# A change to a kernel

A Trainium2 kernel in Tile for eight cores. Each change is traced through the code before it is run; then its result is given, and at the end why.

## The inputs

From the reference program:

~~~python
kernel_name = 'mk_seq_postln_d2_jaxref_r8_36e66a'
~~~

The reference program's inputs, by name, type and shape, before any split over the cores:

~~~text
L0_attn_x: bfloat16 [4, 512, 512]
L0_attn_Wqkv: bfloat16 [512, 384]
L0_attn_bqkv: bfloat16 [384]
L0_attn_Wo: bfloat16 [128, 512]
L0_attn_bo: bfloat16 [512]
L0_ffn_gate_w: bfloat16 [2048, 512]
L0_ffn_gate_scale: bfloat16 [2048, 1]
L0_ffn_up_w: bfloat16 [2048, 512]
L0_ffn_up_scale: bfloat16 [2048, 1]
L0_ffn_down_w: bfloat16 [512, 2048]
L0_ffn_down_scale: bfloat16 [512, 1]
L1_attn_Wqkv: bfloat16 [512, 384]
L1_attn_bqkv: bfloat16 [384]
L1_attn_Wo: bfloat16 [128, 512]
L1_attn_bo: bfloat16 [512]
L1_ffn_w1: bfloat16 [1376, 512]
L1_ffn_w2: bfloat16 [1376, 512]
L1_ffn_w3: bfloat16 [512, 1376]
~~~

## The kernel

This version passes the check below.

~~~python
import math
import concourse.bass as bass
from concourse import mybir
from concourse.libnrt import PhysicalAddress, get_dma_mask_from_physical, logical_to_physical_core_id
from concourse.masks import make_identity
A = mybir.AluOpType
AF = mybir.ActivationFunctionType
AX = mybir.AxisListType
BF = mybir.dt.bfloat16
F32 = mybir.dt.float32
I16 = mybir.dt.int16
I32 = mybir.dt.int32
EIGHT = ("core_a", "core_b", "hbm")
NF4 = [-1.0, -0.6961928009986877, -0.5250730514526367, -0.39491748809814453, -0.28444138169288635,
       -0.18477343022823334, -0.09105003625154495, 0.0, 0.07958029955625534, 0.16093020141124725,
       0.24611230194568634, 0.33791524171829224, 0.44070982933044434, 0.5626170039176941,
       0.7229568362236023, 1.0]
BOUNDS = [(a + b) * 0.5 for a, b in zip(NF4[:-1], NF4[1:])]
NSCALE = 32766.0
def _bf(v):
    import numpy as np
    u = np.array([v], np.float32).view(np.uint32).astype(np.uint64)
    u = ((u + 0x7FFF + ((u >> 16) & 1)) >> 16) << 16
    return float(u.astype(np.uint32).view(np.float32)[0])
def _chain(codes):
    steps, acc = [], 0.0
    for c in codes:
        d = _bf(_bf(c) - acc)
        steps.append(d)
        acc = _bf(acc + d)
    return steps
def input_shard_spec():
    return {
        "L0_attn_x": (("core_a", "core_b"), None, None),
        "L0_ffn_gate_w": (EIGHT, None),
        "L0_ffn_gate_scale": (EIGHT, None),
        "L0_ffn_up_w": (EIGHT, None),
        "L0_ffn_up_scale": (EIGHT, None),
        "L0_ffn_down_w": (None, EIGHT),
        "L1_ffn_w1": (None, EIGHT),
        "L1_ffn_w2": (None, EIGHT),
        "L1_ffn_w3": (EIGHT, None),
    }
def kernel(tc, ins, outs):
    nc = tc.nc
    E = mybir.EngineType
    with tc.sbuf_pool(name="cst", bufs=1) as cp, tc.sbuf_pool(name="wk", bufs=2) as wk, tc.sbuf_pool(name="hp", bufs=1) as hp, \
            tc.psum_pool(name="ps", bufs=2) as ps, \
            tc.manual_schedule(engines={E.PE, E.Activation, E.DVE, E.Pool, E.SP}):
        _body(tc, nc, ins, outs, cp, wk, hp, ps)
def _body(tc, nc, ins, outs, cp, wk, hp, ps):
    V, S, P, T = nc.vector, nc.scalar, nc.gpsimd, nc.tensor
    out = outs[0][:, :, :].rearrange("b s d -> (b s) d")
    G = [list(range(8))]
    SC = 1.0 / math.sqrt(128.0)
    def ct(shape, dt, name):
        return cp.tile(shape, dt, name=name)
    def bank(tag, dt=F32):
        return ps.tile([128, 512] if dt == F32 else [128, 1024], dt, name=tag, tag=tag)
    xa = ct([128, 4, 512], BF, "xa")
    x_d = ins["L0_attn_x"][0, :, :].rearrange("(h p j) c -> p h (j c)", h=2, p=128, j=2)
    xv = xa[:].rearrange("p (h j) c -> p h (j c)", h=2)
    gud = ct([128, 3, 1024], BF, "gud")
    gw = gud[:, 0, :].rearrange("p (a b) -> p a b", a=2)
    uw = gud[:, 1, :].rearrange("p (a b) -> p a b", a=2)
    dw = gud[:, 2, :].rearrange("p (a b) -> p a b", a=4)
    wqkv = [ct([128, 4, 384], BF, f"wqkv{l}") for l in range(2)]
    wo = [ct([128, 512], BF, f"wo{l}") for l in range(2)]
    bqkv = [ct([128, 3], BF, f"bqkv{l}") for l in range(2)]
    bob = [ct([128, 512], BF, f"bob{l}") for l in range(2)]
    gsc = ct([128, 3, 4], BF, "gsc")
    nf = ct([128, 33, 64], BF, "nf")
    part = ct([128, 4], F32, "part")
    pall = [ct([128, 8, 2], F32, f"pall{h}") for h in range(2)]
    wz = ct([128, 128], BF, "wz")
    V.memset(wz[:], 0.0)
    def warm(n, tag="o"):
        pt = bank(tag)
        for _ in range(n):
            T.matmul(pt[:], lhsT=wz[:], rhs=wz[:].unsqueeze(1).to_broadcast([128, 4, 128]), start=True, stop=True)
    zero = ct([128, 1], F32, "zero")
    junk = ct([128, 1], BF, "junk")
    guT = [ct([128, 2, 4, 128], BF, f"guT{j}") for j in range(2)]
    guA = [ct([128, 8, 2, 4, 128], BF, f"guA{j}") for j in range(2)]
    dT = ct([128, 2, 512], BF, "dT")
    dA = ct([128, 8, 2, 512], BF, "dA")
    w12A = ct([128, 8, 1376], BF, "w12A")
    w3A = ct([128, 8, 11, 64], BF, "w3A")
    kv = ct([128, 512], BF, "kv")
    kvr = ct([128, 512], BF, "kvr")
    yo = [ct([128, 512], BF, f"yo{i}") for i in range(2)]
    g0 = guA[0][:].rearrange("p r m c h -> p (r m c h)")
    yA = [g0[:, 4096 * i:4096 * (i + 1)].rearrange("p (r d) -> p r d", r=8) for i in range(2)]
    shared = [*pall, guA[0], guA[1], dA, w12A, w3A, kvr]
    with tc.collective(replica_groups=G, shared_outs=[t[:] for t in shared], sems=13) as cc:
        P.memset(nf[:, 10:11, :], 0.0)
        P.memset(nf[:, 21:22, :], 0.0)
        P.memset(nf[:, 32:33, :], 0.0)
        P.memset(gsc[:, 0:2, 2:4], 0.0)
        w3T = ct([128, 11, 64], BF, "w3T")
        P.memset(w3T[96:128, 10, :], 0.0)
        mhalf = ct([128, 1], F32, "mhalf")
        P.memset(mhalf[:], -0.5)
        ident = ct([128, 128], BF, "ident")
        make_identity(nc, ident[:])
        ones = ct([128, 128], F32, "ones")
        P.memset(ones[:], 1.0)
        V.memset(zero[:], 0.0)
        V.memset(part[:, 3:4], 0.0)
        bqf = [ct([128, 3], F32, f"bqf{l}") for l in range(2)]
        sp = ct([128, 3, 4], F32, "sp")
        sn = ct([128, 3, 4], F32, "sn")
        def load_wqkv(l):
            nc.sync.dma_start(out=wqkv[l][:], in_=ins[f"L{l}_attn_Wqkv"][:, :].rearrange("(k p) f -> p k f", p=128))
        def load_wo(l):
            nc.sync.dma_start(out=wo[l][:], in_=ins[f"L{l}_attn_Wo"][:, :])
            nc.sync.dma_start(out=bob[l][:], in_=ins[f"L{l}_attn_bo"][:].unsqueeze(0).to_broadcast([128, 512]))
        def load_b(l, eng):
            with nc.allow_non_contiguous_dma(reason="small bias"):
                eng.dma_start(out=bqkv[l][:], in_=ins[f"L{l}_attn_bqkv"][:].rearrange("(k p) -> p k", p=128))
        nc.sync.dma_start(out=gw[:], in_=ins["L0_ffn_gate_w"][:, :].rearrange("(j p) d -> p j d", p=128))
        nc.sync.dma_start(out=uw[:], in_=ins["L0_ffn_up_w"][:, :].rearrange("(j p) d -> p j d", p=128))
        sp_pid = nc.sync.partition_id()
        half = sp_pid % 2
        nc.sync.dma_start(out=xv[:, 0:1, :], in_=x_d[:, bass.ds(half, 1), :])
        nc.sync.dma_start(out=xv[:, 1:2, :], in_=x_d[:, bass.ds(1 - half, 1), :])
        load_wqkv(0)
        nc.sync.dma_start(out=dw[:], in_=ins["L0_ffn_down_w"][:, :].rearrange("(b p) h -> p b h", p=128))
        with nc.allow_non_contiguous_dma(reason="small scales"):
            S.dma_start(out=gsc[:, 0, 0:2], in_=ins["L0_ffn_gate_scale"][:, :].rearrange("(j p) o -> p (j o)", p=128))
            S.dma_start(out=gsc[:, 1, 0:2], in_=ins["L0_ffn_up_scale"][:, :].rearrange("(j p) o -> p (j o)", p=128))
            S.dma_start(out=gsc[:, 2, 0:4], in_=ins["L0_ffn_down_scale"][:, :].rearrange("(j p) o -> p (j o)", p=128))
        load_b(0, S)
        load_wo(0)
        for w, key in ((0, "L1_ffn_w1"), (1, "L1_ffn_w2")):
            src = ins[key][:, :]
            nc.sync.dma_start(out=nf[:, 11 * w:11 * w + 10, :], in_=src[0:1280, :].rearrange("(p t) d -> p t d", t=10))
            nc.sync.dma_start(out=nf[0:96, 11 * w + 10, :], in_=src[1280:1376, :])
        w3f = ins["L1_ffn_w3"][:, :].rearrange("(pr two) h -> pr (two h)", two=2)
        for g in range(4):
            n = min(704, 2752 - 704 * g)
            nc.sync.dma_start(out=nf[32 * g:32 * g + 32, 22:33, :].rearrange("p a b -> p (a b)")[:, 0:n],
                              in_=w3f[:, 704 * g:704 * g + n])
        load_b(1, nc.sync)
        load_wqkv(1)
        load_wo(1)
        def evac_bias(dst, src, bias, eng):
            if eng == "s":
                S.activation(out=dst, in_=src, func=AF.Identity, bias=bias)
            else:
                V.tensor_scalar(out=dst, in0=src, scalar1=bias, scalar2=None, op0=A.add)
        def copy(dst, src, eng):
            if eng == "s":
                S.activation(out=dst, in_=src, func=AF.Copy)
            else:
                V.tensor_copy(dst, src)
        sems = list(cc.sems)
        def bcast(dst, src, rep, sizes=None):
            s = sems.pop(0)
            inc = cc.remote_dma_broadcast_einops(dst, src, remote_sem=s, repeat=rep, sizes=sizes)
            cc.wait_inc(s, inc, acquire=[dst])
        def peer(arm, rank):
            phys = logical_to_physical_core_id(arm.logical - arm.logical % 8 + rank, arm.node_id_4)
            return PhysicalAddress.from_phys(phys, node_id=arm.node_id_4), get_dma_mask_from_physical(arm.pa.phys, phys)
        def pair_swap(dst, src):
            s = sems.pop(0)
            for arm in tc.SwitchCoreId([mybir.EngineType.Pool]):
                pa, mask = peer(arm, arm.logical % 8 ^ 1)
                cc.remote_dma(dst, src, remote_sem=s, pid=pa.pnc, routing_id=pa.rid, dma_engine_mask=mask)
                cc.wait_inc(s, mask.bit_count(), acquire=[dst])
        def gather(dst, src):
            halves = [(range(1, 4), sems.pop(0)), (range(4, 8), sems.pop(0))]
            for arm in tc.SwitchCoreId([mybir.EngineType.Pool]):
                me = arm.logical % 8
                for ranks, s in halves:
                    if me in ranks:
                        pa, mask = peer(arm, 0)
                        cc.remote_dma(dst[:, me, :], src, remote_sem=s, pid=pa.pnc, routing_id=pa.rid, dma_engine_mask=mask)
                    if not me:
                        n = sum(peer(arm, r)[1].bit_count() for r in ranks)
                        cc.wait_inc(s, n, acquire=[dst[:, ranks[0]:ranks[-1] + 1, :]])
        am = ct([128, 33], F32, "am")
        rv = ct([128, 33], F32, "rv")
        actq, finals = [], []
        def fillA(n):
            for _ in range(n):
                if actq:
                    actq.pop(0)()
        def absmax(c):
            s = slice(11 * c, 11 * c + 11)
            V.tensor_reduce(out=am[:, s], in_=nf[:, s, :], axis=AX.X, op=A.max, apply_absolute_value=True)
            V.tensor_scalar(out=rv[:, s], in0=am[:, s], scalar1=1e-30, scalar2=1.0 / NSCALE, op0=A.max, op1=A.mult)
            V.reciprocal(rv[:, s], rv[:, s])
        nis, done = {}, [0, 0, 0]
        def scale_in(c):
            nis[c] = wk.tile([128, 704], I16, name="ni")
            def one(t):
                S.activation(out=nis[c][:, t * 64:(t + 1) * 64], in_=nf[:, 11 * c + t, :], func=AF.Copy, scale=rv[:, 11 * c + t:11 * c + t + 1])
                done[c] += 1
            actq.extend([lambda t=t: one(t) for t in range(11)])
        def nf4():
            while done[0] < 11:
                fillA(1)
            absmax(1)
            scale_in(1)
            yield 1000
            ni = nis[0]
            neg = list(zip(range(6, -1, -1), _chain(NF4[6::-1])))
            pos = list(zip(range(7, 15), _chain(NF4[8:])))
            nacc = pacc = None
            for k in range(8):
                if k < 7:
                    i, d = neg[k]
                    t = wk.tile([128, 704], BF, name="nt", bufs=5)
                    V.tensor_scalar(out=t[:], in0=ni[:], scalar1=BOUNDS[i] * NSCALE, scalar2=d, op0=A.is_le, op1=A.mult)
                    if nacc is None:
                        nacc = t
                    else:
                        a2 = wk.tile([128, 704], BF, name="na")
                        (V if k < 2 else P).tensor_tensor(out=a2[:], in0=nacc[:], in1=t[:], op=A.add)
                        nacc = a2
                    yield 690 if 0 < k < 2 else 255
                i, d = pos[k]
                t = wk.tile([128, 704], BF, name="pa") if pacc is None else wk.tile([128, 704], BF, name="pt", bufs=1)
                V.tensor_scalar(out=t[:], in0=ni[:], scalar1=BOUNDS[i] * NSCALE, scalar2=d, op0=A.is_gt, op1=A.mult)
                if pacc is None:
                    pacc = t
                else:
                    a2 = wk.tile([128, 704], BF, name="pa")
                    V.tensor_tensor(out=a2[:], in0=pacc[:], in1=t[:], op=A.add)
                    pacc = a2
                yield 690
            sm = wk.tile([128, 704], BF, name="nsum", bufs=1)
            P.tensor_tensor(out=sm[:], in0=pacc[:], in1=nacc[:], op=A.add)
            def one(t):
                S.activation(out=wq[0][:, t, :], in_=sm[:, t * 64:(t + 1) * 64], func=AF.Copy, scale=am[:, t:t + 1])
            finals.append(lambda: actq.extend([lambda t=t: one(t) for t in range(11)]))
        masks = {1: [], 2: []}
        steps = [(i, d, A.is_le) for i, d in zip(range(6, -1, -1), _chain(NF4[6::-1]))]
        steps += [(i, d, A.is_gt) for i, d in zip(range(7, 15), _chain(NF4[8:]))]
        todo = {1: list(steps), 2: list(steps)}
        accs = {}
        def mask_steps(c):
            xTf, xaf, wqf = (a[:].rearrange("p a b -> p (a b)") for a in (xT, xa, wqkv[0]))
            gf = gud[:].rearrange("p a b -> p (a b)")
            slots = [gf[:, 704 * k:704 * (k + 1)] for k in range(4)]
            slots += [a[:, 704 * k:704 * (k + 1)] for a in (xTf, xaf, wqf) for k in range(2)]
            while done[c] < 11:
                fillA(1)
            while todo[c]:
                i, d, op = todo[c].pop(0)
                t = slots.pop(0) if slots else wk.tile([128, 704], BF, name="nt", bufs=5)[:]
                V.tensor_scalar(out=t, in0=nis[c][:], scalar1=BOUNDS[i] * NSCALE, scalar2=d, op0=op, op1=A.mult)
                masks[c].append(t)
                yield 255
        def accumulate(c, n):
            for _ in range(n):
                if c not in accs:
                    accs[c] = [bank("u"), bank("g"), 0]
                acc = accs[c]
                k = acc[2]
                acc[2] += 1
                t = masks[c].pop(0)
                T.matmul(acc[0][:], lhsT=ident[:], rhs=t[:, 0:512], start=k == 0, stop=k == 14)
                T.matmul(acc[1][:, 0:192], lhsT=ident[:], rhs=t[:, 512:704], start=k == 0, stop=k == 14)
        def scaled(c, h):
            a, b = ((0, 8), (8, 11))[h]
            V.tensor_tensor(out=wq[c][:, a:b, :], in0=blocks(accs[c][h][:, 0:(b - a) * 64]),
                            in1=am[:, 11 * c + a:11 * c + b].unsqueeze(2).to_broadcast([128, b - a, 64]), op=A.mult)
        wq = [ct([128, 11, 64], BF, f"wq{c}") for c in range(3)]
        w3q = wq[2]
        wT = {}
        def finish12(c, t0, n):
            if t0 == 0:
                wT[c] = wk.tile([64, 1376], BF, name="wT")
            pt = bank("tp", BF)
            cols = 0
            for t in range(t0, t0 + n):
                r = 128 if t < 10 else 96
                T.transpose(pt[0:64, cols:cols + r], wq[c][0:r, t, :], ident[0:r, 0:r])
                cols += r
            S.activation(out=wT[c][:, t0 * 128:t0 * 128 + cols], in_=pt[0:64, 0:cols], func=AF.Copy)
        def trans12(c):
            finish12(c, 0, 8)
            finish12(c, 8, 3)
        def send12(c):
            bcast(w12A[:, 4 * c:4 * c + 4, :], wT[c][:], "R (i q) f -> S (R q) i f", {"i": 4, "q": 16})
        def scatter3():
            wT[2] = w3o = wk.tile([64, 1376], BF, name="wT")
            w3qf = w3q[:].rearrange("p a b -> p (a b)")
            for g, f0, n, odd, h0 in ((0, 0, 704, 0, 0), (1, 0, 672, 0, 704), (1, 672, 32, 1, 0), (2, 0, 704, 1, 32), (3, 0, 640, 1, 736)):
                nc.sync.dma_start(out=w3o[odd:64:2, h0:h0 + n], in_=w3qf[32 * g:32 * g + 32, f0:f0 + n])
        def finish3():
            pt = bank("tp", BF)
            w3o = wT[2]
            w3p = w3o[:, 0:1280].rearrange("o (p t) -> o t p", t=10)
            for t in range(11):
                if t < 10:
                    T.transpose(pt[:, t * 64:(t + 1) * 64], w3p[:, t, :], ident[0:64, 0:64])
                else:
                    T.transpose(pt[0:96, t * 64:(t + 1) * 64], w3o[:, 1280:1376], ident[0:64, 0:64])
            S.activation(out=w3T[:, 0:10, :].rearrange("p a b -> p (a b)"), in_=pt[:, 0:640], func=AF.Copy)
            S.activation(out=w3T[0:96, 10, :], in_=pt[0:96, 640:704], func=AF.Copy)
            bcast(w3A[:].rearrange("p r t o -> p r (t o)"), w3T[:].rearrange("p t o -> p (t o)"), "R p f -> S p R f")
        def nf4_all():
            yield from nf4()
            yield from mask_steps(1)
        gen = nf4_all()
        gen2 = mask_steps(2)
        def ts3(n):
            for _ in range(n):
                next(gen2, None)
        def fill(budget):
            while budget > 0:
                c = next(gen, None)
                if c is None:
                    return
                budget -= c
        def blocks(t):
            return t.rearrange("p (a b) -> p a b", b=64)
        def flat(t):
            return t.rearrange("p a b -> p (a b)")
        scr = hp.tile([128, 1024], BF, name="da")
        S.activation(out=scr[:], in_=flat(gw[:]), func=AF.Abs, accum_out=part[:, 0:1])
        V.tensor_reduce(out=part[:, 1:2], in_=flat(uw[:]), axis=AX.X, op=A.add, apply_absolute_value=True)
        bcast(pall[0][:], part[:, 0:2], "R p k -> S p R k")
        V.tensor_copy(sp[:], gsc[:])
        V.tensor_scalar(out=sn[:], in0=gsc[:], scalar1=-1.0, scalar2=None, op0=A.mult)
        V.tensor_copy(bqf[0][:], bqkv[0][:])
        xT = ct([128, 4, 512], BF, "xT")
        warm(10)
        pts = [bank("tp", BF) for _ in range(2)]
        for h in range(2):
            for c in range(4):
                for k in range(2 * h, 2 * h + 2):
                    T.transpose(pts[c // 2][:, (c % 2) * 512 + k * 128: (c % 2) * 512 + (k + 1) * 128], xa[:, k, c * 128:(c + 1) * 128], ident[:])
            if h == 0:
                warm(3)
        for c in range(4):
            copy(xT[:, c, :], pts[c // 2][:, (c % 2) * 512:(c % 2 + 1) * 512], "vs"[c % 2])
        KT = ct([128, 512], BF, "KT0")
        QT = [ct([128, 256], BF, f"QT{l}") for l in range(2)]
        V0 = ct([128, 4, 128], BF, "V0")
        qp = bank("u")
        for c in range(4):
            T.matmul(qp[:, 0:256], lhsT=wqkv[0][:, c, 0:128], rhs=xT[:, c, 0:256], start=c == 0, stop=c == 3)
        red = ct([128, 4], F32, "red")
        thr = ct([128, 2, 3], F32, "thr")
        k7 = 0.7 / (2048.0 * 512.0)
        def thresholds(h, n):
            V.tensor_reduce(out=red[:, 2 * h:2 * h + 2], in_=pall[h][:].rearrange("p r k -> p k r"), axis=AX.X, op=A.add)
            tp = bank("o")
            T.matmul(tp[:, 0:n], lhsT=ones[:], rhs=red[:, 2 * h:2 * h + n], start=True, stop=True)
            V.tensor_scalar(out=thr[:, 0, 2 * h:2 * h + n], in0=tp[:, 0:n], scalar1=k7, scalar2=None, op0=A.mult)
            V.tensor_scalar(out=thr[:, 1, 2 * h:2 * h + n], in0=tp[:, 0:n], scalar1=-k7, scalar2=None, op0=A.mult)
        thresholds(0, 2)
        kp = bank("g")
        for c in range(4):
            T.matmul(kp[:], lhsT=wqkv[0][:, c, 128:256], rhs=xT[:, c, :], start=c == 0, stop=c == 3)
        def ternary(dst_p, dst_n, src, m, col):
            V.tensor_scalar(out=dst_p, in0=src, scalar1=thr[:, 0, m:m + 1], scalar2=sp[:, m, col:col + 1], op0=A.is_gt, op1=A.mult)
            V.tensor_scalar(out=dst_n, in0=src, scalar1=thr[:, 1, m:m + 1], scalar2=sn[:, m, col:col + 1], op0=A.is_lt, op1=A.mult)
        tern = {}
        def gu_tern(j, m):
            a = wk.tile([128, 512], BF, name="ta")
            b = wk.tile([128, 512], BF, name="tb")
            ternary(a[:], b[:], (gw, uw)[m][:, j, :], m, j)
            tern[j, m] = a, b
        def gu_trans(j, m):
            a, b = tern[j, m]
            pt = bank("tp")
            for c in range(4):
                T.matmul(pt[:, c * 128:(c + 1) * 128], lhsT=a[:, c * 128:(c + 1) * 128], rhs=ident[:], start=True, stop=False)
                T.matmul(pt[:, c * 128:(c + 1) * 128], lhsT=b[:, c * 128:(c + 1) * 128], rhs=ident[:], start=False, stop=True)
            S.activation(out=guT[j][:, m, :, :].rearrange("p a b -> p (a b)"), in_=pt[:], func=AF.Copy)
        def gu_send(j):
            bcast(guA[j][:].rearrange("p r m c h -> p r (m c h)"), guT[j][:].rearrange("p m c h -> p (m c h)"),
                  "R p f -> S p R f")
        da = hp.tile([128, 4, 256], BF, name="da")
        db = hp.tile([128, 4, 256], BF, name="db")
        def d_tern(b4):
            ternary(da[:, b4, :], db[:, b4, :], dw[:, b4, :], 2, b4)
        def d_trans():
            for j in range(2):
                pt = bank("tp")
                for b4 in range(4):
                    T.matmul(pt[:, b4 * 128:(b4 + 1) * 128], lhsT=da[:, b4, j * 128:(j + 1) * 128], rhs=ident[:], start=True, stop=False)
                    T.matmul(pt[:, b4 * 128:(b4 + 1) * 128], lhsT=db[:, b4, j * 128:(j + 1) * 128], rhs=ident[:], start=False, stop=True)
                S.activation(out=dT[:, j, :], in_=pt[:], func=AF.Copy)
            bcast(dA[:].rearrange("p r j o -> p r (j o)"), dT[:].rearrange("p j o -> p (j o)"), "R p f -> S p R f")
        def bias_row(l, tag):
            bp = bank(tag)
            T.matmul(bp[:], lhsT=bqkv[l][:, 2:3].to_broadcast([128, 128]), rhs=wo[l][:], start=True, stop=True)
            b = ct([128, 512], F32, f"bo{l}")
            V.tensor_tensor(out=b[:], in0=bp[:], in1=bob[l][:], op=A.add)
            return b
        def scores(l, i, keys):
            sc = bank("o")
            n = 512 // len(keys)
            for h, kh in enumerate(keys):
                T.matmul(sc[:, h * n:(h + 1) * n], lhsT=QT[l][:, i * 128:(i + 1) * 128], rhs=kh, start=True, stop=True)
            nm = wk.tile([128, 1], F32, name=f"nm{i}")
            mx = wk.tile([128, 1], F32, name=f"mx{i}")
            V.tensor_reduce(out=mx[:], in_=sc[:], axis=AX.X, op=A.max)
            V.tensor_scalar(out=nm[:], in0=mx[:], scalar1=-SC, scalar2=None, op0=A.mult)
            pr = hp.tile([128, 512], BF, name=f"pr{i}")
            sm = wk.tile([128, 1], F32, name=f"sm{i}")
            S.activation(out=pr[:], in_=sc[:], func=AF.Exp, bias=nm[:], scale=SC, accum_out=sm[:])
            return pr, sm
        def probsT(pr, i, eng):
            pt = bank("tp", BF)
            for k in range(4):
                T.transpose(pt[:, k * 128:(k + 1) * 128], pr[:, k * 128:(k + 1) * 128], ident[:])
            pT = hp.tile([128, 4, 128], BF, name=f"pT{i}")
            copy(pT[:].rearrange("p a b -> p (a b)"), pt[:, 0:512], eng)
            return pT
        def pv_wo(l, i, pT, vals, eng):
            op = bank("u")
            for k in range(4):
                T.matmul(op[:, 0:128], lhsT=vals(k), rhs=pT[:, k, :], start=k == 0, stop=k == 3)
            oT = wk.tile([128, 128], BF, name=f"oT{i}")
            copy(oT[:], op[:, 0:128], eng)
            wp = bank("g")
            T.matmul(wp[:], lhsT=oT[:], rhs=wo[l][:], start=True, stop=True)
            return wp
        def residual(wp, sm, xb, i):
            ri = wk.tile([128, 1], F32, name=f"ri{i}")
            V.reciprocal(ri[:], sm[:])
            y = hp.tile([128, 512], F32, name=f"y{i}")
            V.scalar_tensor_tensor(out=y[:], in0=wp[:], scalar=ri[:], in1=xb[:, i, :], op0=A.mult, op1=A.add)
            return y
        def layernorm(y, dst, i, view=lambda a: a, mid=lambda: None):
            st = wk.tile([128, 6], F32, name=f"st{i}")
            V.bn_stats(out=st[:], in_=y[:])
            mv = wk.tile([128, 2], F32, name=f"mv{i}")
            V.bn_aggr(out=mv[:], in_=st[:])
            ve = wk.tile([128, 1], F32, name=f"ve{i}")
            V.tensor_scalar(out=ve[:], in0=mv[:, 1:2], scalar1=1e-5, scalar2=None, op0=A.add)
            rs = wk.tile([128, 1], F32, name=f"rs{i}")
            P.tensor_tensor(out=rs[:], in0=ve[:], in1=mhalf[:], op=A.pow)
            mid()
            V.tensor_scalar(out=dst, in0=view(y[:]), scalar1=mv[:, 0:1], scalar2=rs[:], op0=A.subtract, op1=A.mult)
        def transposed(src, dst, i, eng):
            pt = bank("tp", BF)
            for c in range(4):
                T.transpose(pt[:, c * 128:(c + 1) * 128], src[:, c * 128:(c + 1) * 128], ident[:])
            copy(dst[:, :, i * 128:(i + 1) * 128], pt[:, 0:512].rearrange("p (a b) -> p a b", a=4), eng)
        def gate_up(tiles, gl, ul, xTt, hid, n0=0, nt=256, budget=0, na=0, after=lambda: None):
            gp, up = bank("g"), bank("u")
            rows = tiles[0][1]
            for dstp, wl in ((gp, gl), (up, ul)):
                for n, (t, _) in enumerate(tiles):
                    for c in range(4):
                        T.matmul(dstp[0:rows, n * nt:(n + 1) * nt], lhsT=wl(t, c, rows), rhs=xTt[:, c, n0:n0 + nt],
                                 start=c == 0, stop=c == 3)
            N = len(tiles) * nt
            sg = wk.tile([128, 512], BF, name="sg")
            S.activation(out=sg[0:rows, 0:N], in_=gp[0:rows, 0:N], func=AF.Silu)
            t = tiles[0][0]
            V.tensor_tensor(out=hid[0:rows, t:t + len(tiles), n0:n0 + nt], in0=up[0:rows, 0:N].rearrange("p (a b) -> p a b", b=nt),
                            in1=sg[0:rows, 0:N].rearrange("p (a b) -> p a b", b=nt), op=A.mult)
            after()
            fill(budget)
            fillA(na)
        evac_bias(QT[0][:], qp[:, 0:256], bqf[0][:, 0:1], "s")
        evac_bias(KT[:], kp[:], bqf[0][:, 1:2], "s")
        for m in range(2):
            gu_tern(0, m)
        bo0 = bias_row(0, "u")
        xb = hp.tile([128, 2, 512], F32, name="xb", tag="xb")
        for m in range(2):
            gu_trans(0, m)
        gu_send(0)
        scr2 = hp.tile([128, 1024], BF, name="db")
        S.activation(out=scr2[:], in_=flat(dw[:]), func=AF.Abs, accum_out=part[:, 2:3])
        pr0, sm0 = scores(0, 0, [KT[:]])
        pr1, sm1 = scores(0, 1, [KT[:]])
        for i in range(2):
            P.tensor_tensor(out=xb[:, i, :], in0=xa[:, i, :], in1=bo0[:], op=A.add)
        vp = bank("g")
        for k in range(4):
            for c in range(4):
                T.matmul(vp[:, k * 128:(k + 1) * 128], lhsT=xT[:, c, k * 128:(k + 1) * 128],
                         rhs=wqkv[0][:, c, 256:384], start=c == 0, stop=c == 3)
        V.tensor_copy(V0[:].rearrange("p a b -> p (a b)"), vp[:])
        pT0 = probsT(pr0, 0, "v")
        pT1 = probsT(pr1, 1, "s")
        warm(2, "g")
        wp0 = pv_wo(0, 0, pT0, lambda k: V0[:, k, :], "v")
        wp1 = pv_wo(0, 1, pT1, lambda k: V0[:, k, :], "s")
        S.activation(out=junk[:], in_=zero[:], func=AF.Silu)
        bcast(pall[1][:], part[:, 2:4], "R p k -> S p R k")
        x1 = ct([128, 2, 512], BF, "x1")
        x1T = hp.tile([128, 4, 256], BF, name="x1T", tag="xTt")
        y0 = residual(wp0, sm0, xb, 0)
        layernorm(y0, x1[:, 0, :], 0, mid=lambda: gu_tern(1, 0))
        warm(5)
        transposed(x1[:, 0, :], x1T, 0, "s")
        gu_trans(1, 0)
        thresholds(1, 1)
        y1 = residual(wp1, sm1, xb, 1)
        layernorm(y1, x1[:, 1, :], 1, mid=lambda: gu_tern(1, 1))
        absmax(0)
        scale_in(0)
        hid = hp.tile([128, 16, 256], BF, name="hid", tag="hid")
        budgets = [0, 0, 1300, 1500, 1500, 1500, 1500, 1500]
        def gu0(j, i, after=(lambda: None,) * 2):
            for t, f in zip((8 * j, 8 * j + 4), after):
                gate_up([(t + k, 128) for k in range(4)], lambda t, c, r: guA[t // 8][:, t % 8, 0, c, :],
                        lambda t, c, r: guA[t // 8][:, t % 8, 1, c, :], x1T, hid, n0=i * 128, nt=128, after=f,
                        budget=budgets.pop(0), na=5)
        def gu1_trans():
            gu_trans(1, 1)
            gu_send(1)
            transposed(x1[:, 1, :], x1T, 1, "s")
            for b4 in range(3):
                d_tern(b4)
        def d_rest():
            d_tern(3)
        gu0(0, 0, (gu1_trans, d_rest))
        gu0(0, 1)
        d_trans()
        gu0(1, 0)
        bo1 = bias_row(1, "o")
        gu0(1, 1)
        V.tensor_copy(bqf[1][:], bqkv[1][:])
        x2 = ct([128, 2, 512], BF, "x2")
        x2T = hp.tile([128, 4, 256], BF, name="x2T", tag="xTt")
        kvb = {}
        def down0(i):
            dp = bank("o")
            for t in range(16):
                T.matmul(dp[:], lhsT=hid[:, t, i * 128:(i + 1) * 128], rhs=dA[:, t % 8, t // 8, :], start=t == 0, stop=t == 15)
            return dp
        def ln2(dp, i):
            y = hp.tile([128, 512], F32, name=f"y{i}")
            V.tensor_tensor(out=y[:], in0=dp[:], in1=x1[:, i, :], op=A.add)
            layernorm(y, x2[:, i, :], i, mid=lambda: fill(500) if not i else ts3(3))
        def kv_proj(i, eng):
            s = slice(i * 128, (i + 1) * 128)
            kp = bank("g")
            for c in range(4):
                T.matmul(kp[:, 0:128], lhsT=wqkv[1][:, c, 128:256], rhs=x2T[:, c, s], start=c == 0, stop=c == 3)
            evac_bias(kv[:, s], kp[:, 0:128], bqf[1][:, 1:2], "s")
            vp = bank("u")
            for c in range(4):
                T.matmul(vp[:, 0:128], lhsT=x2T[:, c, s], rhs=wqkv[1][:, c, 256:384], start=c == 0, stop=c == 3)
            copy(kv[:, 256 + i * 128:384 + i * 128], vp[:, 0:128], eng)
        def q_proj(i):
            s = slice(i * 128, (i + 1) * 128)
            qp = bank("g")
            for c in range(4):
                T.matmul(qp[:, 0:128], lhsT=wqkv[1][:, c, 0:128], rhs=x2T[:, c, s], start=c == 0, stop=c == 3)
            evac_bias(QT[1][:, s], qp[:, 0:128], bqf[1][:, 0:1], "s")
        S.activation(out=junk[:], in_=zero[:], func=AF.Exp)
        dp0 = down0(0)
        fill(9000)
        while finals:
            finals.pop()()
        fillA(len(actq))
        absmax(2)
        ln2(dp0, 0)
        scale_in(2)
        dp1 = down0(1)
        trans12(0)
        transposed(x2[:, 0, :], x2T, 0, "s")
        kv_proj(0, "s")
        q_proj(0)
        fillA(len(actq))
        accumulate(1, 6)
        xb1 = hp.tile([128, 2, 512], F32, name="xb1", tag="xb")
        P.tensor_tensor(out=xb1[:, 0, :], in0=x2[:, 0, :], in1=bo1[:], op=A.add)
        ln2(dp1, 1)
        transposed(x2[:, 1, :], x2T, 1, "v")
        accumulate(1, 1)
        kv_proj(1, "v")
        pair_swap(kvr[:], kv[:])
        q_proj(1)
        accumulate(1, 8)
        send12(0)
        P.tensor_tensor(out=xb1[:, 1, :], in0=x2[:, 1, :], in1=bo1[:], op=A.add)
        ts3(5)
        keys = [kv[:, 0:256], kvr[:, 0:256]]
        vals = lambda k: (kv, kvr)[k // 2][:, 256 + (k % 2) * 128:384 + (k % 2) * 128]
        pr0, sm0 = scores(1, 0, keys)
        pr1, sm1 = scores(1, 1, keys)
        scaled(1, 0)
        pT0 = probsT(pr0, 0, "v")
        scaled(1, 1)
        pT1 = probsT(pr1, 1, "s")
        wp0 = pv_wo(1, 0, pT0, vals, "v")
        ts3(4)
        trans12(1)
        send12(1)
        wp1 = pv_wo(1, 1, pT1, vals, "s")
        S.activation(out=junk[:], in_=zero[:], func=AF.Silu)
        accumulate(2, 7)
        x3 = ct([128, 2, 4, 8, 16], BF, "x3")
        x3T = hp.tile([128, 4, 256], BF, name="x3T", tag="xTt")
        p3 = lambda a: a.rearrange("p (R j q) -> p R j q", R=8, j=4)
        hid1 = hp.tile([128, 11, 256], BF, name="hid1", tag="hid")
        y0 = residual(wp0, sm0, xb1, 0)
        layernorm(y0, x3[:, 0].rearrange("p j R q -> p R j q"), 0, p3, mid=lambda: ts3(3))
        accumulate(2, 5)
        transposed(x3[:, 0].rearrange("p j R q -> p (j R q)"), x3T, 0, "s")
        y1 = residual(wp1, sm1, xb1, 1)
        layernorm(y1, x3[:, 1].rearrange("p j R q -> p R j q"), 1, p3, mid=lambda: ts3(3))
        accumulate(2, 3)
        scaled(2, 0)
        scaled(2, 1)
        scatter3()
        def gu1(i, between=lambda: None):
            for tl in ([(t, 128) for t in range(0, 4)], [(t, 128) for t in range(4, 8)], [(8, 128), (9, 128)], [(10, 96)]):
                gate_up(tl, lambda t, c, r: w12A[:, c, t * 128:t * 128 + r], lambda t, c, r: w12A[:, 4 + c, t * 128:t * 128 + r],
                        x3T, hid1, n0=i * 128, nt=128, budget=0)
                between()
        outv = out.rearrange("(r p j) d -> p r j d", r=8, p=128, j=2)
        def down1(i):
            dp = bank("o")
            for t in range(11):
                r = 128 if t < 10 else 96
                T.matmul(dp[:], lhsT=hid1[0:r, t, i * 128:(i + 1) * 128], rhs=w3A[0:r, :, t, :], start=t == 0, stop=t == 10)
            y = hp.tile([128, 512], F32, name=f"y{i}")
            V.tensor_tensor(out=p3(y[:]), in0=p3(dp[:]), in1=x3[:, i].rearrange("p j R q -> p R j q"), op=A.add)
            layernorm(y, yo[i][:], i)
            gather(yA[i], yo[i][:])
            with tc.If(sp_pid == 0):
                nc.sync.dma_start(out=outv[:, 0, i, :], in_=yo[i][:])
                nc.sync.dma_start(out=outv[:, 1:4, i, :], in_=yA[i][:, 1:4, :])
                nc.sync.dma_start(out=outv[:, 4:8, i, :], in_=yA[i][:, 4:8, :])
        gu1(0)
        transposed(x3[:, 1].rearrange("p j R q -> p (j R q)"), x3T, 1, "s")
        finish3()
        gu1(1)
        down1(0)
        down1(1)
~~~

## The check

Each version is built for the chip and then run in the instruction-level simulator with its race detector on. The run must end, and the outputs must be finite and agree with the reference within bounds. A version can fail by a data race, a semaphore race, a deadlock, NaN or inf, wrong values, a read of memory that it has not written, or a refusal by the build. The simulator fills memory that was never written with NaN and refuses most reads of bytes that still belong to an earlier tile. Tile gives a tile its slot at its first write; tiles of one tag take their slots in the order in which the code first writes them, while other ready work may be reordered; a deadlock over slots is found when the kernel is built. The race detector takes semaphore waits and drains, with what follows from them, as order. Queue order serves between TensorE's matmuls and transposes, except in the row-tile case below; on another engine it does not order a compute instruction's write after an earlier compute instruction's read, whatever the distance. It also counts as data races, when nothing orders them, two engines on one PSUM bank and 32-partition quadrant, reads included; two matmuls from different row tiles of one tiling mode into one bank and quadrant; and two Pool instructions in which different Q7 cores both read or both write the same 16 partitions, the cores being counted from each operand's start partition. A wait on an engine's compute instruction covers its earlier compute instructions. Most reads of SBUF or PSUM bytes last written under another tensor's name are refused, padding included.

## Change 1, to the kernel above

~~~diff
--- before.py
+++ after.py
@@ -199,16 +199,15 @@
                 done[c] += 1
             actq.extend([lambda t=t: one(t) for t in range(11)])
         def nf4():
-            while done[0] < 11:
-                fillA(1)
-            absmax(1)
-            scale_in(1)
-            yield 1000
             ni = nis[0]
             neg = list(zip(range(6, -1, -1), _chain(NF4[6::-1])))
             pos = list(zip(range(7, 15), _chain(NF4[8:])))
             nacc = pacc = None
             for k in range(8):
+                if k == 1:
+                    absmax(1)
+                    scale_in(1)
+                    yield 1000
                 if k < 7:
                     i, d = neg[k]
                     t = wk.tile([128, 704], BF, name="nt", bufs=5)
@@ -238,21 +237,36 @@
         masks = {1: [], 2: []}
         steps = [(i, d, A.is_le) for i, d in zip(range(6, -1, -1), _chain(NF4[6::-1]))]
         steps += [(i, d, A.is_gt) for i, d in zip(range(7, 15), _chain(NF4[8:]))]
-        todo = {1: list(steps), 2: list(steps)}
+        total = {1: 8, 2: 15}
         accs = {}
-        def mask_steps(c):
+        slots = []
+        def dead():
             xTf, xaf, wqf = (a[:].rearrange("p a b -> p (a b)") for a in (xT, xa, wqkv[0]))
             gf = gud[:].rearrange("p a b -> p (a b)")
-            slots = [gf[:, 704 * k:704 * (k + 1)] for k in range(4)]
-            slots += [a[:, 704 * k:704 * (k + 1)] for a in (xTf, xaf, wqf) for k in range(2)]
+            slots.extend(gf[:, 704 * k:704 * (k + 1)] for k in range(4))
+            slots.extend(a[:, 704 * k:704 * (k + 1)] for a in (xTf, xaf, wqf) for k in range(2))
+        def mask_steps(c, pairs):
             while done[c] < 11:
                 fillA(1)
-            while todo[c]:
-                i, d, op = todo[c].pop(0)
+            first = None
+            for n, (i, d, op) in enumerate(steps):
+                if c == 1 and n == 3:
+                    absmax(2)
+                    scale_in(2)
+                    yield 1000
                 t = slots.pop(0) if slots else wk.tile([128, 704], BF, name="nt", bufs=5)[:]
                 V.tensor_scalar(out=t, in0=nis[c][:], scalar1=BOUNDS[i] * NSCALE, scalar2=d, op0=op, op1=A.mult)
-                masks[c].append(t)
                 yield 255
+                if n >= 2 * pairs:
+                    masks[c].append(t)
+                elif first is None:
+                    first = t
+                else:
+                    V.tensor_tensor(out=first, in0=first, in1=t, op=A.add)
+                    masks[c].append(first)
+                    slots.append(t)
+                    first = None
+                    yield 435
         def accumulate(c, n):
             for _ in range(n):
                 if c not in accs:
@@ -260,9 +274,11 @@
                 acc = accs[c]
                 k = acc[2]
                 acc[2] += 1
+                while not masks[c]:
+                    fill(1)
                 t = masks[c].pop(0)
-                T.matmul(acc[0][:], lhsT=ident[:], rhs=t[:, 0:512], start=k == 0, stop=k == 14)
-                T.matmul(acc[1][:, 0:192], lhsT=ident[:], rhs=t[:, 512:704], start=k == 0, stop=k == 14)
+                T.matmul(acc[0][:], lhsT=ident[:], rhs=t[:, 0:512], start=k == 0, stop=k == total[c] - 1)
+                T.matmul(acc[1][:, 0:192], lhsT=ident[:], rhs=t[:, 512:704], start=k == 0, stop=k == total[c] - 1)
         def scaled(c, h):
             a, b = ((0, 8), (8, 11))[h]
             V.tensor_tensor(out=wq[c][:, a:b, :], in0=blocks(accs[c][h][:, 0:(b - a) * 64]),
@@ -270,19 +286,19 @@
         wq = [ct([128, 11, 64], BF, f"wq{c}") for c in range(3)]
         w3q = wq[2]
         wT = {}
-        def finish12(c, t0, n):
+        def finish12(c, t0, n, tag):
             if t0 == 0:
                 wT[c] = wk.tile([64, 1376], BF, name="wT")
-            pt = bank("tp", BF)
+            pt = bank(tag, BF)
             cols = 0
             for t in range(t0, t0 + n):
                 r = 128 if t < 10 else 96
                 T.transpose(pt[0:64, cols:cols + r], wq[c][0:r, t, :], ident[0:r, 0:r])
                 cols += r
             S.activation(out=wT[c][:, t0 * 128:t0 * 128 + cols], in_=pt[0:64, 0:cols], func=AF.Copy)
-        def trans12(c):
-            finish12(c, 0, 8)
-            finish12(c, 8, 3)
+        def trans12(c, tag="tp"):
+            finish12(c, 0, 8, tag)
+            finish12(c, 8, 3, tag)
         def send12(c):
             bcast(w12A[:, 4 * c:4 * c + 4, :], wT[c][:], "R (i q) f -> S (R q) i f", {"i": 4, "q": 16})
         def scatter3():
@@ -304,12 +320,10 @@
             bcast(w3A[:].rearrange("p r t o -> p r (t o)"), w3T[:].rearrange("p t o -> p (t o)"), "R p f -> S p R f")
         def nf4_all():
             yield from nf4()
-            yield from mask_steps(1)
+            dead()
+            yield from mask_steps(1, 7)
+            yield from mask_steps(2, 0)
         gen = nf4_all()
-        gen2 = mask_steps(2)
-        def ts3(n):
-            for _ in range(n):
-                next(gen2, None)
         def fill(budget):
             while budget > 0:
                 c = next(gen, None)
@@ -347,13 +361,15 @@
         red = ct([128, 4], F32, "red")
         thr = ct([128, 2, 3], F32, "thr")
         k7 = 0.7 / (2048.0 * 512.0)
-        def thresholds(h, n):
+        def threshold_sum(h, n):
             V.tensor_reduce(out=red[:, 2 * h:2 * h + 2], in_=pall[h][:].rearrange("p r k -> p k r"), axis=AX.X, op=A.add)
             tp = bank("o")
             T.matmul(tp[:, 0:n], lhsT=ones[:], rhs=red[:, 2 * h:2 * h + n], start=True, stop=True)
+            return tp
+        def threshold_scale(tp, h, n):
             V.tensor_scalar(out=thr[:, 0, 2 * h:2 * h + n], in0=tp[:, 0:n], scalar1=k7, scalar2=None, op0=A.mult)
             V.tensor_scalar(out=thr[:, 1, 2 * h:2 * h + n], in0=tp[:, 0:n], scalar1=-k7, scalar2=None, op0=A.mult)
-        thresholds(0, 2)
+        threshold_scale(threshold_sum(0, 2), 0, 2)
         kp = bank("g")
         for c in range(4):
             T.matmul(kp[:], lhsT=wqkv[0][:, c, 128:256], rhs=xT[:, c, :], start=c == 0, stop=c == 3)
@@ -414,15 +430,19 @@
             pT = hp.tile([128, 4, 128], BF, name=f"pT{i}")
             copy(pT[:].rearrange("p a b -> p (a b)"), pt[:, 0:512], eng)
             return pT
-        def pv_wo(l, i, pT, vals, eng):
+        def pv(i, pT, vals, eng):
             op = bank("u")
             for k in range(4):
                 T.matmul(op[:, 0:128], lhsT=vals(k), rhs=pT[:, k, :], start=k == 0, stop=k == 3)
             oT = wk.tile([128, 128], BF, name=f"oT{i}")
             copy(oT[:], op[:, 0:128], eng)
+            return oT
+        def proj_o(l, oT):
             wp = bank("g")
             T.matmul(wp[:], lhsT=oT[:], rhs=wo[l][:], start=True, stop=True)
             return wp
+        def pv_wo(l, i, pT, vals, eng):
+            return proj_o(l, pv(i, pT, vals, eng))
         def residual(wp, sm, xb, i):
             ri = wk.tile([128, 1], F32, name=f"ri{i}")
             V.reciprocal(ri[:], sm[:])
@@ -445,23 +465,25 @@
             for c in range(4):
                 T.transpose(pt[:, c * 128:(c + 1) * 128], src[:, c * 128:(c + 1) * 128], ident[:])
             copy(dst[:, :, i * 128:(i + 1) * 128], pt[:, 0:512].rearrange("p (a b) -> p a b", a=4), eng)
-        def gate_up(tiles, gl, ul, xTt, hid, n0=0, nt=256, budget=0, na=0, after=lambda: None):
-            gp, up = bank("g"), bank("u")
-            rows = tiles[0][1]
-            for dstp, wl in ((gp, gl), (up, ul)):
-                for n, (t, _) in enumerate(tiles):
-                    for c in range(4):
-                        T.matmul(dstp[0:rows, n * nt:(n + 1) * nt], lhsT=wl(t, c, rows), rhs=xTt[:, c, n0:n0 + nt],
-                                 start=c == 0, stop=c == 3)
-            N = len(tiles) * nt
+        def gate(tiles, gl, xTt, n0=0, nt=256):
+            gp = bank("g")
+            mm_tiles(gp, tiles, gl, xTt, n0, nt)
+            rows, N = tiles[0][1], len(tiles) * nt
             sg = wk.tile([128, 512], BF, name="sg")
             S.activation(out=sg[0:rows, 0:N], in_=gp[0:rows, 0:N], func=AF.Silu)
-            t = tiles[0][0]
-            V.tensor_tensor(out=hid[0:rows, t:t + len(tiles), n0:n0 + nt], in0=up[0:rows, 0:N].rearrange("p (a b) -> p a b", b=nt),
+            return sg
+        def mm_tiles(dst, tiles, wl, xTt, n0, nt):
+            rows = tiles[0][1]
+            for n, (t, _) in enumerate(tiles):
+                for c in range(4):
+                    T.matmul(dst[0:rows, n * nt:(n + 1) * nt], lhsT=wl(t, c, rows), rhs=xTt[:, c, n0:n0 + nt],
+                             start=c == 0, stop=c == 3)
+        def up(sg, tiles, ul, xTt, hid, n0=0, nt=256):
+            pt = bank("u")
+            mm_tiles(pt, tiles, ul, xTt, n0, nt)
+            (t, rows), N = tiles[0], len(tiles) * nt
+            V.tensor_tensor(out=hid[0:rows, t:t + len(tiles), n0:n0 + nt], in0=pt[0:rows, 0:N].rearrange("p (a b) -> p a b", b=nt),
                             in1=sg[0:rows, 0:N].rearrange("p (a b) -> p a b", b=nt), op=A.mult)
-            after()
-            fill(budget)
-            fillA(na)
         evac_bias(QT[0][:], qp[:, 0:256], bqf[0][:, 0:1], "s")
         evac_bias(KT[:], kp[:], bqf[0][:, 1:2], "s")
         for m in range(2):
@@ -484,31 +506,40 @@
                          rhs=wqkv[0][:, c, 256:384], start=c == 0, stop=c == 3)
         V.tensor_copy(V0[:].rearrange("p a b -> p (a b)"), vp[:])
         pT0 = probsT(pr0, 0, "v")
+        absmax(0)
+        scale_in(0)
         pT1 = probsT(pr1, 1, "s")
         warm(2, "g")
         wp0 = pv_wo(0, 0, pT0, lambda k: V0[:, k, :], "v")
+        fillA(4)
         wp1 = pv_wo(0, 1, pT1, lambda k: V0[:, k, :], "s")
         S.activation(out=junk[:], in_=zero[:], func=AF.Silu)
+        fillA(7)
         bcast(pall[1][:], part[:, 2:4], "R p k -> S p R k")
         x1 = ct([128, 2, 512], BF, "x1")
         x1T = hp.tile([128, 4, 256], BF, name="x1T", tag="xTt")
         y0 = residual(wp0, sm0, xb, 0)
         layernorm(y0, x1[:, 0, :], 0, mid=lambda: gu_tern(1, 0))
-        warm(5)
+        warm(6)
         transposed(x1[:, 0, :], x1T, 0, "s")
         gu_trans(1, 0)
-        thresholds(1, 1)
         y1 = residual(wp1, sm1, xb, 1)
-        layernorm(y1, x1[:, 1, :], 1, mid=lambda: gu_tern(1, 1))
-        absmax(0)
-        scale_in(0)
+        tp = threshold_sum(1, 1)
+        def mid1():
+            threshold_scale(tp, 1, 1)
+            gu_tern(1, 1)
+        layernorm(y1, x1[:, 1, :], 1, mid=mid1)
+        fill(600)
         hid = hp.tile([128, 16, 256], BF, name="hid", tag="hid")
-        budgets = [0, 0, 1300, 1500, 1500, 1500, 1500, 1500]
+        budgets = [0, 900, 1500, 1500, 1500, 1500, 1500, 1500]
         def gu0(j, i, after=(lambda: None,) * 2):
             for t, f in zip((8 * j, 8 * j + 4), after):
-                gate_up([(t + k, 128) for k in range(4)], lambda t, c, r: guA[t // 8][:, t % 8, 0, c, :],
-                        lambda t, c, r: guA[t // 8][:, t % 8, 1, c, :], x1T, hid, n0=i * 128, nt=128, after=f,
-                        budget=budgets.pop(0), na=5)
+                tl = [(t + k, 128) for k in range(4)]
+                sg = gate(tl, lambda t, c, r: guA[t // 8][:, t % 8, 0, c, :], x1T, i * 128, 128)
+                up(sg, tl, lambda t, c, r: guA[t // 8][:, t % 8, 1, c, :], x1T, hid, i * 128, 128)
+                f()
+                fill(budgets.pop(0))
+                fillA(5)
         def gu1_trans():
             gu_trans(1, 1)
             gu_send(1)
@@ -535,7 +566,7 @@
         def ln2(dp, i):
             y = hp.tile([128, 512], F32, name=f"y{i}")
             V.tensor_tensor(out=y[:], in0=dp[:], in1=x1[:, i, :], op=A.add)
-            layernorm(y, x2[:, i, :], i, mid=lambda: fill(500) if not i else ts3(3))
+            layernorm(y, x2[:, i, :], i, mid=lambda: fill(750))
         def kv_proj(i, eng):
             s = slice(i * 128, (i + 1) * 128)
             kp = bank("g")
@@ -554,66 +585,72 @@
             evac_bias(QT[1][:, s], qp[:, 0:128], bqf[1][:, 0:1], "s")
         S.activation(out=junk[:], in_=zero[:], func=AF.Exp)
         dp0 = down0(0)
-        fill(9000)
+        fill(3500)
         while finals:
             finals.pop()()
         fillA(len(actq))
-        absmax(2)
         ln2(dp0, 0)
-        scale_in(2)
         dp1 = down0(1)
         trans12(0)
         transposed(x2[:, 0, :], x2T, 0, "s")
         kv_proj(0, "s")
         q_proj(0)
         fillA(len(actq))
-        accumulate(1, 6)
         xb1 = hp.tile([128, 2, 512], F32, name="xb1", tag="xb")
         P.tensor_tensor(out=xb1[:, 0, :], in0=x2[:, 0, :], in1=bo1[:], op=A.add)
+        fill(1500)
+        accumulate(1, 5)
         ln2(dp1, 1)
         transposed(x2[:, 1, :], x2T, 1, "v")
         accumulate(1, 1)
         kv_proj(1, "v")
         pair_swap(kvr[:], kv[:])
         q_proj(1)
-        accumulate(1, 8)
+        accumulate(1, 2)
         send12(0)
         P.tensor_tensor(out=xb1[:, 1, :], in0=x2[:, 1, :], in1=bo1[:], op=A.add)
-        ts3(5)
+        scaled(1, 0)
+        scaled(1, 1)
         keys = [kv[:, 0:256], kvr[:, 0:256]]
         vals = lambda k: (kv, kvr)[k // 2][:, 256 + (k % 2) * 128:384 + (k % 2) * 128]
         pr0, sm0 = scores(1, 0, keys)
         pr1, sm1 = scores(1, 1, keys)
-        scaled(1, 0)
+        fill(500)
+        accumulate(2, 4)
         pT0 = probsT(pr0, 0, "v")
-        scaled(1, 1)
         pT1 = probsT(pr1, 1, "s")
-        wp0 = pv_wo(1, 0, pT0, vals, "v")
-        ts3(4)
-        trans12(1)
+        fill(255)
+        op0 = pv(0, pT0, vals, "v")
+        trans12(1, "o")
         send12(1)
-        wp1 = pv_wo(1, 1, pT1, vals, "s")
+        wp0 = proj_o(1, op0)
+        op1 = pv(1, pT1, vals, "v")
+        wp1 = proj_o(1, op1)
         S.activation(out=junk[:], in_=zero[:], func=AF.Silu)
-        accumulate(2, 7)
+        accumulate(2, 4)
         x3 = ct([128, 2, 4, 8, 16], BF, "x3")
         x3T = hp.tile([128, 4, 256], BF, name="x3T", tag="xTt")
         p3 = lambda a: a.rearrange("p (R j q) -> p R j q", R=8, j=4)
         hid1 = hp.tile([128, 11, 256], BF, name="hid1", tag="hid")
         y0 = residual(wp0, sm0, xb1, 0)
-        layernorm(y0, x3[:, 0].rearrange("p j R q -> p R j q"), 0, p3, mid=lambda: ts3(3))
-        accumulate(2, 5)
+        layernorm(y0, x3[:, 0].rearrange("p j R q -> p R j q"), 0, p3, mid=lambda: fill(750))
+        accumulate(2, 4)
         transposed(x3[:, 0].rearrange("p j R q -> p (j R q)"), x3T, 0, "s")
         y1 = residual(wp1, sm1, xb1, 1)
-        layernorm(y1, x3[:, 1].rearrange("p j R q -> p R j q"), 1, p3, mid=lambda: ts3(3))
+        layernorm(y1, x3[:, 1].rearrange("p j R q -> p R j q"), 1, p3, mid=lambda: fill(9000))
         accumulate(2, 3)
         scaled(2, 0)
         scaled(2, 1)
         scatter3()
-        def gu1(i, between=lambda: None):
-            for tl in ([(t, 128) for t in range(0, 4)], [(t, 128) for t in range(4, 8)], [(8, 128), (9, 128)], [(10, 96)]):
-                gate_up(tl, lambda t, c, r: w12A[:, c, t * 128:t * 128 + r], lambda t, c, r: w12A[:, 4 + c, t * 128:t * 128 + r],
-                        x3T, hid1, n0=i * 128, nt=128, budget=0)
-                between()
+        def gu1(i):
+            g1 = lambda tl: (gate(tl, lambda t, c, r: w12A[:, c, t * 128:t * 128 + r], x3T, i * 128, 128), tl)
+            u1 = lambda sg, tl: up(sg, tl, lambda t, c, r: w12A[:, 4 + c, t * 128:t * 128 + r], x3T, hid1, i * 128, 128)
+            a = g1([(t, 128) for t in range(0, 4)])
+            b = g1([(t, 128) for t in range(4, 8)])
+            u1(*a)
+            u1(*b)
+            u1(*g1([(8, 128), (9, 128)]))
+            u1(*g1([(10, 96)]))
         outv = out.rearrange("(r p j) d -> p r j d", r=8, p=128, j=2)
         def down1(i):
             dp = bank("o")
~~~

### Trace

1. The diff, hunk by hunk.
 - `nf4`: drops the `while done[0] < 11` guard and moves `absmax(1)`/`scale_in(1)` to `k == 1` (tags ni, nt, pa, pt).
 - `mask_steps`: `slots` becomes one shared list filled by `dead()` (4 views of gud, 2 each of xT, xa, wqkv[0]). c=1 masks are summed in pairs in place, one slot per pair is returned, and `absmax(2)`/`scale_in(2)` run at n=3.
 - `accumulate`: `total = {1: 8, 2: 15}`, and it fills when `masks[c]` is empty.
 - `finish12`/`trans12`: a bank tag argument.
 - `nf4_all`: one generator runs nf4, c=1 and c=2; `gen2`/`ts3` are gone.
 - `thresholds`, `pv_wo` and `gate_up` are each split in two.
 - Main sequence: `absmax(0)` earlier, new `fill` budgets, c=2 accumulation before `pv`, gate order changed in `gu1`.

2. Removed guard on `done[0]`. Does nf4 read `nis[0]` before all 11 activations are emitted? `scale_in(0)` queues 11; `fillA(4)` and `fillA(7)` emit 4 + 7 = 11, and the first `fill(600)` comes later. All 704 columns are written before `ni` is read.

3. Generator position up to c=2, by the yields:
 - `fill(600)`: 255 + 690 = 945 (k=0 done).
 - Budget 0: nothing. Budget 900: 1000 (`absmax(1)`).
 - 1500: 690+690+255 = 1635. 1500: 690+255+690 = 1635. 1500: 255+690+255+690 = 1890. 1500: 255+690+690 = 1635, which reaches pos k=7.
 - 1500: `dead()`, then 255+255+435+255+1000 = 2200. 1500: 255+435+255+255+435 = 1635 (pairs 0 to 2 done).
 - `fill(3500)`: three more pairs at 945 each, plus 945 for the last, 3780.
 The sum is 16355. nf4 costs 8740 and c=1 costs 15·255 + 7·435 + 1000 = 7870, 16610 in all; 255 is left, namely n=14. The count agrees.

4. Early overwriting through `dead()`. Are gud, xT, xa, wqkv[0] still needed? `dead()` runs in the first fill of `gu0(1,1)`. The last readers are emitted earlier: `d_tern(3)` in `gu0(0,0)`, V0's matmuls, and the Pool `xb` adds of xa. Widths fit: 4·704 = 2816 of 3072, and 1408 of 1536 or 2048. No value is lost.

5. Pair sums and the slot list. With slots s0..s9, the first five pairs return s1, s3, s5, s7, s9. Pair 5 takes s1, s3 and returns s3; pair 6 takes s5, s7 and returns s7; n=14 takes s9. The kept sums lie in s0, s2, s4, s6, s8, s1, s5, s9, all distinct. The list is left with s3 and s7. Seven pairs and one single make 8, matching `total[1]`, and 5 + 1 + 2 = 8 are consumed. The in-place add has identical in and out patterns, and Tile orders its dependency on the earlier write.

6. c=2 masks: 15 draws with two list slots left, and nothing appends again because `pairs` is 0. So m0 = s3, m1 = s7, and m2..m14 are thirteen "nt" tiles with `bufs=5`. Earlier nt tiles of nf4 are all consumed by its adds before this. The live limit is therefore m0..m6 until a c=2 matmul releases m2.

7. When are they written? `ln2(dp0, 0)` runs `fill(750)`: n=14, m0, m1 (765). Then `fill(1500)` before `accumulate(1, 5)` runs six steps: m2, m3, m4, m5, m6, m7 (1530). m7 is the sixth nt tile and needs m2's slot. m2 is read only by `T.matmul(... rhs=t[:, 0:512] ...)` in `accumulate(2, 4)`, the first c=2 accumulation, which pops m0..m3 after `scores(1, 1, keys)`.

8. Can that matmul run while VectorE waits at m7? All five engines are named in `tc.manual_schedule`, so the printed order is taken as each queue's order. After m7 VectorE still has to issue `ln2(dp1, 1)`, whose output x2[:, 1] feeds `transposed(x2[:, 1, :], x2T, 1, "v")` on TensorE. That transpose precedes `kv_proj(1)`, `q_proj(1)`, `scores` and then `accumulate(2, 4)` on the TensorE queue. So m7 waits for the c=2 matmul of m2, that matmul waits behind the transpose, and the transpose waits for VectorE work behind m7. `tc.manual_schedule` keeps TensorE in program order, so the matmul cannot pass the transpose.

9. Could a smaller real count avoid this? Before `accumulate(2, 4)` the fills also emit m8, m9, m10 (`fill(750)`) and m11, m12 (`fill(500)`): 13 masks against 7 places. A miscount of one step would not help. The old version gave c=2 its own ten slots and waited on c=1 matmuls only, so its five nt tiles sufficed; here the kept c=1 sums never return their slots.

10. Remaining places. PSUM "g": acc2, wp0 and wp1 contend for two slots; wp1 waits for `residual(wp0)`, which VectorE can issue without wp1, so that alone closes. "o" in trans12: two banks follow the two score banks, already read by Exp. The [128,1024] bf16 bank equals the 2 KiB fp32 bank. The split `gate`/`up` in `gu1` keeps two sg tiles live with bufs=2, and the third is written after `u1(*a)` is emitted, so it closes. `ni` for c=2 reuses the slot of `nis[0]`, whose last reader in nf4 is already emitted.

11. Weighing: the nt slot cycle is fixed by printed counts and engine order and precedes any value comparison; the build would detect it. The only doubt is whether the scheduler could move ready VectorE work past m7, which `manual_schedule` over all engines argues against. No competing race or value fault was found. The forecast is a deadlock over nt slots.

Verdict before the run: it deadlocks (chance of passing: 7 in 100).

### Result

The version deadlocked.

~~~text
concourse.bass_interp.DeadlockException: Deadlock detected!
Tile nt_1030 (needed by I-1031, InstTensorScalarPtr from kernel.py::258) is waiting for a slot of tag 'nt' (without tag= or offset=, a tile's tag is its name) of pool 'wk' (bufs=5); all of that tag's slots are held by nt_1020, nt_1022, nt_1024, nt_1026, nt_1028.
If the tiles on a line above must be live at the same time, raise bufs= for their tag or give some of them another tag.
Core 0, ins I-1045, InstTensorTensor from kernel.py::568 deadlocked waiting for instruction I-1031, InstTensorScalarPtr from kernel.py::258 to start in instruction I-1045
Core 0, ins I-1047, InstBNStats from kernel.py::454 deadlocked waiting for instruction I-1045, InstTensorTensor from kernel.py::568 to complete in instruction I-1047
Core 0, ins I-1049, InstBNStatsAggregate from kernel.py::456 deadlocked waiting for instruction I-1047, InstBNStats from kernel.py::454 to complete in instruction I-1049
Core 0, ins I-1051, InstTensorScalarPtr from kernel.py::458 deadlocked waiting for instruction I-1049, InstBNStatsAggregate from kernel.py::456 to complete in instruction I-1051
Core 0, ins I-1053, InstTensorTensor from kernel.py::460 deadlocked waiting for instruction I-1051, InstTensorScalarPtr from kernel.py::458 to complete in instruction I-1053
Core 0, ins I-1055, InstTensorScalarPtr from kernel.py::258 deadlocked waiting for instruction I-1051, InstTensorScalarPtr from kernel.py::458 to start in instruction I-1055
Core 0, ins I-1055, InstTensorScalarPtr from kernel.py::258 deadlocked waiting for instruction I-1031, InstTensorScalarPtr from kernel.py::258 to start in instruction I-1055
Core 0, ins I-1057, InstTensorScalarPtr from kernel.py::258 deadlocked waiting for instruction I-1055, InstTensorScalarPtr from kernel.py::258 to start in instruction I-1057
Core 0, ins I-1060, InstTensorScalarPtr from 
~~~

## Trying a fix

Trace steps 6 to 8 found this fault. `nt_1020` to `nt_1028` are m2 to m6, `nt_1030` is m7 at line 258, and I-1045 at line 568 is the `ln2(dp1, 1)` add queued behind it. The repair must return the eight consumed c=1 places, with `accumulate(1, 5)` ahead of `fill(1500)`.

~~~diff
--- before.py
+++ after.py
@@ -280,4 +280,6 @@
                 T.matmul(acc[0][:], lhsT=ident[:], rhs=t[:, 0:512], start=k == 0, stop=k == total[c] - 1)
                 T.matmul(acc[1][:, 0:192], lhsT=ident[:], rhs=t[:, 512:704], start=k == 0, stop=k == total[c] - 1)
+                if c == 1:
+                    slots.append(t)
         def scaled(c, h):
             a, b = ((0, 8), (8, 11))[h]
@@ -599,6 +601,6 @@
         xb1 = hp.tile([128, 2, 512], F32, name="xb1", tag="xb")
         P.tensor_tensor(out=xb1[:, 0, :], in0=x2[:, 0, :], in1=bo1[:], op=A.add)
+        accumulate(1, 5)
         fill(1500)
-        accumulate(1, 5)
         ln2(dp1, 1)
         transposed(x2[:, 1, :], x2T, 1, "v")
~~~

Places become 2 + 8 + 5 = 15: m2 to m6 take returned views, m7 to m10 take nt tiles, m11 to m13 views, m14 the fifth nt tile. Each reused view waits only for matmuls emitted earlier, so no cycle forms, and no space is added. The c=1 masks are already there when `accumulate(1, 5)` moves up. The risk is a second fault: a PSUM slot around `wp1`, or rounding in the pair sums; both look sound. Chance of passing: 85 in 100.

The patched version passed the check.

The pass confirms that fifteen places serve the fifteen c=2 masks; the patched version was not run on a chip. The patch cures the fault. It gives up an overlap: m2 to m6 now wait for c=1 matmuls queued behind `q_proj(0)`. "The repair must return" all eight with `accumulate(1, 5)` first is too strong: by the same count `bufs=13` for `nt` also gives fifteen places, at the price of space. Neither hunk was run alone.

## Why change 1 failed

The message gives the deciding rule: a tile waits for a slot of its tag. The Trainium skill's TensorE page adds that matmuls start and complete in program order. Before the change, c=2 had a fresh list of the same ten ranges that c=1 had used, each free once c=1's matmuls had read it, and five `nt` tiles: 15 places.

On a chip. The build stops while the instructions are being ordered, so no program exists and nothing reaches a chip.

The trace in hindsight. The forecast was right, and by the real cause. Steps 6 to 8 decided it.

Recounted: 945 + 1000 + 1635 + 1635 + 1890 + 1635 + 2200 + 1635 + 3780 = 16355 against 16610, leaving n=14; then 765 and 1530. Step 7 says that m2 is read only by the matmul over `t[:, 0:512]`; the one over `t[:, 512:704]` in the same call reads it too, which changes nothing. The ten slots that step 9 calls c=2's own were a fresh list over the same ranges as c=1's.

Step 8 took the printed order as queue order from `manual_schedule`; the message, in which the later add waits for the blocked mask to start, settles that doubt. Step 10's closures on the "g" and "o" banks and on `sg` agree with the patched version, which passes with those lines unchanged.

To carry over. When separate producers are merged into one generator sharing a buffer list, count the masks emitted before the first consumer frees one against the places left, and check that the consumer does not sit behind work queued after the blocked write.
